# A change to a kernel

A Trainium2 kernel in Tile. Each change is traced through the code before it is run; then its result is given, and at the end why.

## The kernel

This version passes the check below. Parts that the changes do not touch are left out, as marked.

~~~python
import math
from contextlib import ExitStack
import concourse.bass as bass
import concourse.tile as tile
from concourse import mybir
from concourse.masks import make_causal_mask, make_identity
from concourse._compat import with_exitstack
F32 = mybir.dt.float32
BF16 = mybir.dt.bfloat16
I32 = mybir.dt.int32
U32 = mybir.dt.uint32
AF = mybir.ActivationFunctionType
ALU = mybir.AluOpType
AX = mybir.AxisListType
PSUM = bass.MemoryType.PSUM
P = 128
D = 256
# ... lines 18 to 22 left out
CAP = 640
@with_exitstack
def kernel_body(ctx: ExitStack, tc: tile.TileContext, a: dict, out: bass.AP):
    nc = tc.nc
    B = a["x"].shape[0]
    NT = B * P
    HALF = NT // 2
    const = ctx.enter_context(tc.tile_pool(name="const", bufs=1))
    xpool = ctx.enter_context(tc.tile_pool(name="xpool", bufs=1))
    wp = ctx.enter_context(tc.tile_pool(name="weights", bufs=1))
    small = ctx.enter_context(tc.tile_pool(name="small", bufs=4))
    def load(pool, shape, src, name, dtype=F32, eng=None):
        t = pool.tile(shape, dtype, name=name)
        (eng or nc.sync).dma_start(t, src)
        return t
    x_t = []
    x_t.append(load(xpool, [P, D], a["x"][0], "x_0"))
    layer0 = ctx.enter_context(ExitStack())
    mw = layer0.enter_context(tc.tile_pool(name="moe_w", bufs=2, side="right"))
    w0 = layer0.enter_context(tc.tile_pool(name="w0", bufs=1, side="right"))
    attn = ctx.enter_context(ExitStack())
    cpool = attn.enter_context(tc.tile_pool(name="ctxpool", bufs=1))
    prep = ctx.enter_context(ExitStack())
    pw0 = prep.enter_context(tc.tile_pool(name="prep", bufs=1))
    w0f = load(pw0, [P, 4, 2, D], a["w0"].rearrange("(c p) w o -> p w c o", p=P), "w0f")
    for b in range(1, B):
# ... lines 49 to 79 stand in the diff
    nc.vector.tensor_copy(identb, ident)
    ones = const.tile([P, P], F32, name="ones")
    nc.gpsimd.memset(ones, 1.0)
    nhalf = const.tile([P, 1], F32, name="nhalf")
    nc.gpsimd.memset(nhalf, -0.5)
    causal = const.tile([P, P], F32, name="causal")
    make_causal_mask(nc, causal, mask_val=NEG)
    caus = const.tile([P, P], BF16, name="caus")
    nc.vector.tensor_copy(caus, causal)
    causT = const.tile([P, P], BF16, name="causT")
    ones16 = const.tile([P, 2, 32], F32, name="ones16")
    ones8 = const.tile([P, 4, 32], F32, name="ones8")
    for t, per in ((ones16, 2), (ones8, 4)):
        nc.gpsimd.memset(t, 0.0)
        for i in range(per):
            nc.gpsimd.memset(t[:, i, i * 32 // per : (i + 1) * 32 // per], 1.0)
    pick = const.tile([P, 4, P], BF16, name="pick")
    nc.vector.tensor_copy(pick, hm[:, 6:10].unsqueeze(2).to_broadcast([P, 4, P]))
    above = const.tile([P, P], BF16, name="above")
    nc.gpsimd.memset(above, 1.0)
    nc.gpsimd.affine_select(
        above, above, pattern=[[1, P]], compare_op=ALU.is_gt, fill=0.0, base=0, channel_multiplier=-1
    )
    onesb = const.tile([P, P], BF16, name="onesb")
    nc.gpsimd.memset(onesb, 1.0)
    iota8 = const.tile([P, 8], F32, name="iota8")
    nc.gpsimd.iota(iota8, [[1, 8]], base=0, channel_multiplier=0, allow_small_or_imprecise_dtypes=True)
    gv = const.tile([P, B, 8], F32, name="gv")
    oh = const.tile([P, B, 2, 8], F32, name="oh")
    place = const.tile([P, B, 2], U32, name="place")
    free = [const.tile([P, 8], F32, name=f"free_{n}") for n in range(2)]
    nc.gpsimd.memset(free[0], 0.0)
    xs = tc.dram_tile([8 * CAP + 8 * NT, D], F32, name="xs")
# ... lines 113 to 121 left out
    def normalised(dst, src):
        st = small.tile([P, 6], F32, name="st")
# ... lines 124 to 128 left out
        nc.vector.tensor_scalar(dst, src, mv[:, 0:1], rstd, ALU.subtract, ALU.mult)
    evacuations = [0]
    def evacuate(dst, src):
        evacuations[0] += 1
        if evacuations[0] % 2:
            nc.vector.tensor_copy(dst, src)
        else:
            nc.scalar.copy(dst, src)
    def mm(*args, **kw):
        tc.keep_in_program_order(nc.tensor.matmul(*args, **kw))
    def turned(out, src, identity):
        tc.keep_in_program_order(nc.tensor.transpose(out, src, identity))
    def score_pools(st, pairs, singles, ahead=4):
        return dict(
            st=st.enter_context(tc.tile_pool(name="ps_st", bufs=pairs, space=PSUM)),
            o=st.enter_context(tc.tile_pool(name="ps_o", bufs=1, space=PSUM)),
            m=st.enter_context(tc.tile_pool(name="ps_m", bufs=singles, space=PSUM)),
            w=st.enter_context(tc.tile_pool(name="att_w", bufs=2)),
            q=st.enter_context(tc.tile_pool(name="att_q", bufs=ahead)),
            v=st.enter_context(tc.tile_pool(name="att_v", bufs=1)),
            p=st.enter_context(tc.tile_pool(name="att_p", bufs=5)),
        )
    def by_beats(H, lag, score, jobs):
        ends = [n for n, _ in jobs]
        for n in range(min(ends), (B - 1) * H + max(ends) + 1):
            s, t, v = (divmod(n - d, H) if 0 <= n - d < B * H else None for d in (0, lag, lag + 2))
            score["beat"](s, t)
            if v:
                score["sums"](*v)
            for at, job in jobs:
                b, rest = divmod(n - at, H)
                if rest == 0 and 0 <= b < B:
                    job(b)
    def head_columns(pool, keys, heads, name):
        hd = 32 * 4 * (2 if keys == 1 else 1) // heads
        per = 32 // hd
        tiles = []
        for n in range(4):
            t = pool.tile([P, heads // per * keys, per * (32 + hd)], F32, name=f"{name}_{n}")
            nc.gpsimd.memset(t, 0.0)
            tiles.append(t)
# ... lines 170 to 172 left out
    def max_columns(pool, name):
        tiles = []
        for n in range(2):
            t = pool.tile([P, 2, P], BF16, name=f"{name}_{n}")
            nc.gpsimd.memset(t, 0.0)
            tiles.append(t)
        return tiles
    def turned_maxima(pl, nm, parts, per):
        at = parts.rearrange("p c (g n) -> p c g n", g=4)
        rest = nm
        for t in range(3):
            part = at[:, :, :, 4 * t : 4 * t + per]
            nc.vector.tensor_copy(part, rest)
            if t < 2:
                left = pl["w"].tile([P, 2, 4, per], F32, name=f"left{t}")
                nc.vector.tensor_tensor(left, rest, part, ALU.subtract)
                rest = left
        pt = pl["m"].tile([P, 2, P], BF16, name="ps_m")
        for c in range(2):
            turned(pt[:, c, :], parts[:, c, :], identb)
        nmT = pl["w"].tile([P, 2, P], BF16, name="nmT")
        nc.scalar.copy(nmT, pt)
        return nmT
    def divided(pl, o):
        r = pl["w"].tile([P, D], F32, name="r")
        nc.scalar.activation(r, o[:, 1, :], AF.Ln)
        nc.scalar.activation(r, r, AF.Exp, scale=-1.0)
        oT = pl["w"].tile([P, 2, P], F32, name="oT")
        nc.vector.tensor_tensor(oT.rearrange("p c q -> p (c q)"), o[:, 0, :], r, ALU.mult)
        return oT
    def rows_of(g):
        return slice(32 * g, 32 * g + 32)
    def causal_scores(pl, kept, scale=1.0):
        def beat(s, t):
            if t:
                zt, gt = kept[t[0]], 2 * t[1]
                pt = pl["st"].tile([P, 2, 2, 2, P], F32, name="ps_st")
# ... lines 210 to 213 left out
                ps = pl["st"].tile([P, 2, 2, 2, P], F32, name="ps_st")
            for on, dst, mask in ((t, t and pt, causT), (s, s and ps, caus)):
                if on:
                    for g in range(2):
                        mm(
                            dst[:, g].rearrange("p c i t -> p (c i) t"), lhsT=identb,
                            rhs=mask.unsqueeze(1).to_broadcast([P, 4, P]), start=True, stop=False,
                        )
            if t:
                for i in range(2):
                    for g in range(2):
                        mm(
# ... lines 226 to 228 left out
            for c in range(2):
                if t:
                    for g in range(2):
                        mm(
# ... lines 233 to 235 left out
                if s:
                    for i in range(2):
                        for g in range(2):
                            mm(
# ... lines 240 to 242 left out
            if s:
                nc.vector.tensor_reduce(
                    zs["nm"].rearrange("p c g n -> p g c n")[:, gs : gs + 2], ps, AX.X, ALU.max, negate=True
                )
            if t:
                pT = pl["p"].tile([P, 2, 2, 2, P], F32, name="pT")
                nc.scalar.activation(pT, pt, AF.Exp, scale=scale)
                zt.setdefault("pT", []).append(pT)
        def sums(b, i):
            z = kept[b]
            if i == 0:
                z["o"] = pl["o"].tile([P, 2, D], F32, name="ps_o")
            o = z["o"]
            for c in range(2):
                for g in range(4):
                    mm(
# ... lines 259 to 261 left out
            for g in range(4):
                mm(
# ... lines 264 to 266 left out
        return dict(beat=beat, sums=sums)
    def cross_scores(pl, heads, kept):
# ... lines 269 to 274 left out
                pt = pl["st"].tile([P, 2, 2, D], F32, name="ps_st")
# ... lines 276 to 280 left out
                ps = pl["st"].tile([P, 2, 2, D], F32, name="ps_st")
# ... lines 282 to 308 left out
        def sums(b, u):
# ... lines 310 to 315 left out
            first, last = u == 0, u == heads // 2 - 1
# ... lines 317 to 330 left out
            t=st.enter_context(tc.tile_pool(name="ps_t", bufs=2, space=PSUM)),
            o=st.enter_context(tc.tile_pool(name="ps_o", bufs=1, space=PSUM)),
# ... lines 333 to 338 left out
        ps = pl["m"].tile([P, 2, P], F32, name="ps_m")
# ... lines 340 to 343 left out
        tiles = []
# ... lines 345 to 360 left out
    def cross_heads(pl, heads, q, k, v, masked=None):
# ... lines 362 to 366 left out
        first = True
        for j in range(per):
            for g in range(4):
                h = g * per + j
                rows = slice(32 * g, 32 * g + 32)
                ps = pl["s"].tile([P, 2, D], F32, name="ps_s")
                pr = pl["p"].tile([P, 2, D], F32, name="pr")
# ... lines 374 to 389 left out
                for qc in range(2):
                    nc.scalar.activation(
                        pr[:, qc, :], src[:, qc, :], AF.Exp, bias=nm[:, qc, h : h + 1], scale=sign,
                        accum_out=l[:, qc, h : h + 1],
# ... lines 394 to 399 left out
                for kc in range(2):
# ... lines 401 to 404 left out
                    first = False
# ... lines 406 to 442 left out
    ps = pprep.tile([P, 4], F32, name="ps_prep")
    nc.tensor.matmul(ps, lhsT=ones, rhs=asum, start=True, stop=True)
# ... lines 445 to 464 left out
    bias = w0.tile([P, 2, D], F32, name="bias")
# ... lines 466 to 471 left out
    some = const.tile([P, 2], F32, name="some")
# ... lines 473 to 487 left out
    with ExitStack() as st:
# ... lines 489 to 503 left out
        def turned_integers(qb, tag):
# ... lines 505 to 507 left out
            qT = pl["w"].tile([P, 2, P], BF16, name=f"qT_{tag}")
# ... lines 509 to 513 left out
        def step(b):
# ... lines 515 to 522 left out
            sv = small.tile([P, 1], F32, name="sv")
            nc.vector.tensor_mul(sv, isx, wmean[:, 2:3])
            kept[b] = xqT, row, sv
        def project(b):
            xqT, row, sv = kept[b]
# ... lines 528 to 562 left out
        def finish(b):
            oqT, so = kept.pop(b)
            po = pl["m"].tile([P, D], F32, name="ps_m")
            for c in range(2):
                mm(po, lhsT=oqT[:, c, :], rhs=wout[:, c, :], start=(c == 0), stop=(c == 1))
            xn = pl["w"].tile([P, D], F32, name="xn")
            nc.vector.scalar_tensor_tensor(xn, po, so, x_t[b], ALU.mult, ALU.add)
            normalised(x_t[b], xn)
# ... lines 571 to 583 left out
    def gate_turn(pl, b):
# ... lines 585 to 587 left out
        xT = pl["w"].tile([P, 2, P], F32, name="gate_xT")
        nc.scalar.copy(xT, pt)
        gates[b] = xT
    def gate(pl, b):
        xT = gates[b]
        pg = pl["m"].tile([P, 8], F32, name="ps_m")
# ... lines 594 to 598 left out
        nc.vector.tensor_reduce(gm, gw, AX.X, ALU.max, negate=True)
        gs = small.tile([P, 1], F32, name="gs")
        nc.scalar.activation(gw, gw, AF.Exp, bias=gm, accum_out=gs)
# ... lines 602 to 614 left out
    def places(pl, b):
# ... lines 616 to 619 left out
        at = small.tile([P, 8], F32, name="at")
# ... lines 621 to 624 left out
        pf = small.tile([P, 2], F32, name="place_f")
        nc.vector.tensor_reduce(pf, own_at, AX.X, ALU.add)
        past = small.tile([P, 2], F32, name="past")
        nc.vector.tensor_scalar(past, gf, float(NT - CAP), float(8 * CAP), ALU.mult, ALU.add)
        nc.vector.scalar_tensor_tensor(past, pf, float(CAP), past, ALU.is_ge, ALU.mult)
        nc.vector.scalar_tensor_tensor(pf, gf, float(CAP), pf, ALU.mult, ALU.add)
        nc.vector.tensor_tensor(place[:, b, :], pf, past, ALU.add)
        for n in range(2):
            nc.gpsimd.indirect_dma_start(
                out=xs[:, :], out_offset=bass.IndirectOffsetOnAxis(ap=place[:, b, n : n + 1], axis=0), in_=x_t[b],
                in_offset=None,
            )
    def cross_finish(pl, b, oT):
        po = pl["m"].tile([P, D], F32, name="ps_m")
        mm(po, lhsT=xw[:, 5, :], rhs=oT.rearrange("p c q -> p (c q)"), start=True, stop=True)
        xn = pl["w"].tile([P, D], F32, name="xn")
        nc.vector.scalar_tensor_tensor(xn, po, xb[:, 4:5], x_t[b], ALU.add, ALU.add)
        normalised(x_t[b], xn)
    def rope_cross_plain(st):
# ... lines 644 to 647 left out
        def side(b, n, src):
            pab = pl["m"].tile([P, 2, D], F32, name="ps_m")
            for i in range(2):
                mm(pab[:, i, :], lhsT=xw[:, 2 * n + i, :], rhs=src, start=True, stop=True)
            return rotated(pl, pab, n, "wq"[n])
        def queries(b):
            q = side(b, 0, x_t[b])
# ... lines 655 to 660 left out
        def values(b):
            pv = pl["m"].tile([P, 2, P], F32, name="ps_m")
            for kc in range(2):
                mm(pv[:, kc, :], lhsT=ctx_t[b][:, kc * P : (kc + 1) * P], rhs=xw[:, 4, :], start=True, stop=True)
            v = kept[b]["v"] = v8[b % 4]
            nc.vector.tensor_tensor(
                own_columns(v, 8), pv.rearrange("p c (g i d) -> p (c g) i d", g=4, i=4),
                bv2.rearrange("p (g i d) -> p g i d", g=8, i=4), ALU.add,
# ... lines 669 to 673 left out
        def finish(b):
            cross_finish(pl, b, kept.pop(b))
        by_beats(
            8, 10, cross_scores(pl, 16, kept),
            [(19, divide), (9, maxima), (-6, queries), (-5, keys), (4, values), (21, finish),
             (22, lambda b: gate_turn(pl, b)), (23, lambda b: gate(pl, b)), (24, lambda b: places(pl, b))],
        )
    def rope_cross_masked(st):
        pl = attention_pools(st)
        v8 = padded(pl["v"], 16, "v8")
        for b in range(B):
            rot = []
            for n, src in ((0, x_t[b]), (1, ctx_t[b])):
                pab = pl["m"].tile([P, 2, D], F32, name="ps_m")
                nc.tensor.matmul(pab[:, 0, :], lhsT=xw[:, 2 * n, :], rhs=src, start=True, stop=True)
                nc.tensor.matmul(pab[:, 1, :], lhsT=xw[:, 2 * n + 1, :], rhs=src, start=True, stop=True)
                rot.append(rotated(pl, pab, n, "w"))
# ... lines 691 to 694 left out
            for kc in range(2):
                nc.tensor.matmul(
                    pv[:, kc, :], lhsT=ctx_t[b][:, kc * P : (kc + 1) * P], rhs=xw[:, 4, :], start=True, stop=True
                )
            vn = pl["w"].tile([P, 2, P], F32, name="v")
            nc.vector.tensor_tensor(vn, pv, bv2.rearrange("p (c d) -> p c d", c=2), ALU.add)
# ... lines 701 to 706 left out
    taken_out = nc.values_load(n_out[0:1, 0:1], min_val=0, max_val=D * D)
    with tc.If(taken_out == 0) as cmp:
        with ExitStack() as st:
            rope_cross_plain(st)
    with cmp.Else():
        with ExitStack() as st:
            rope_cross_masked(st)
    def experts_by_place():
        with ExitStack() as st:
            hp = st.enter_context(tc.tile_pool(name="moe_h", bufs=2))
            ps_h = st.enter_context(tc.tile_pool(name="ps_h", bufs=2, space=PSUM))
            ps_x = st.enter_context(tc.tile_pool(name="ps_x", bufs=2, space=PSUM))
            ps_e = st.enter_context(tc.tile_pool(name="ps_e", bufs=2, space=PSUM))
            C = CAP // P
            H = CAP // 2
            for e in range(8):
                w1, w2, w3 = load_expert(e)
                xe = hp.tile([P, C, D], F32, name="xe")
                nc.sync.dma_start(xe, xs[e * CAP : (e + 1) * CAP, :].rearrange("(c p) d -> p c d", p=P))
                xT = hp.tile([P, 2, CAP], F32, name="xeT")
                for c0 in range(0, C, 2):
                    n = min(2, C - c0)
                    ps = ps_x.tile([P, 2, 2, P], F32, name="ps_x")
                    for c in range(n):
                        for h in range(2):
                            nc.tensor.transpose(ps[:, h, c, :], xe[:, c0 + c, h * P : (h + 1) * P], ident)
                    nc.vector.tensor_copy(
                        xT[:, :, c0 * P : (c0 + n) * P].rearrange("p h (c t) -> p h c t", c=n), ps[:, :, 0:n, :]
                    )
                h1 = hp.tile([P, 4, CAP], F32, name="h1")
                h2 = hp.tile([P, 4, CAP], F32, name="h2")
                for w, src, dst, parts, layer in ((w1, xT, h1, 2, 0), (w2, h1, h2, 4, 1)):
                    for hc in range(4):
                        ps = ps_h.tile([P, 2, 512], F32, name="ps_h")
# ... lines 741 to 746 left out
                        nc.scalar.activation(
                            dst[:, hc, :].rearrange("p (n t) -> p n t", n=2), ps[:, :, 0:H], AF.Gelu,
                            bias=b12[:, layer, e, hc : hc + 1],
                        )
                ye = hp.tile([P, C, D], F32, name="ye")
# ... lines 752 to 759 left out
    def experts_on_all():
        with ExitStack() as st:
            sp = st.enter_context(tc.tile_pool(name="moe_s", bufs=1))
            hp = st.enter_context(tc.tile_pool(name="moe_h", bufs=2))
            ps_h = st.enter_context(tc.tile_pool(name="ps_h", bufs=4, space=PSUM))
            ps_e = st.enter_context(tc.tile_pool(name="ps_e", bufs=3, space=PSUM))
            xT = sp.tile([P, 2, NT], F32, name="xT")
            for b in range(B):
                ps = ps_e.tile([P, 2, P], F32, name="ps_e")
                for c in range(2):
                    nc.tensor.transpose(ps[:, c, :], x_t[b][:, c * P : (c + 1) * P], ident)
                evacuate(xT[:, :, b * P : (b + 1) * P], ps)
            comb = sp.tile([P, B, 8], F32, name="comb")
            com1 = sp.tile([P, B, 8], F32, name="com1")
            for n, t in ((0, comb), (1, com1)):
                nc.vector.tensor_tensor(t, oh[:, :, n, :], gv[:, :, n : n + 1].to_broadcast([P, B, 8]), ALU.mult)
# ... lines 776 to 780 left out
            TB = min(512, NT)
            for e in range(8):
                w1, w2, w3 = load_expert(e)
                for tb in range(NT // TB):
                    cols = slice(tb * TB, (tb + 1) * TB)
                    h1 = hp.tile([P, 4, TB], F32, name="h1")
                    h2 = hp.tile([P, 4, TB], F32, name="h2")
                    for w, src, dst, parts, layer in ((w1, xT[:, :, cols], h1, 2, 0), (w2, h1, h2, 4, 1)):
                        for hc in range(4):
                            ps = ps_h.tile([P, TB], F32, name="ps_h")
# ... lines 791 to 795 left out
                            nc.scalar.activation(dst[:, hc, :], ps, AF.Gelu, bias=b12[:, layer, e, hc : hc + 1])
                    for s in range(TB // P):
                        b = tb * (TB // P) + s
# ... lines 799 to 803 left out
                        ye = hp.tile([P, D], F32, name="ye")
                        nc.vector.tensor_add(ye, ps, b3[:, e, :])
                        nc.vector.scalar_tensor_tensor(x_t[b], ye, comb[:, b, e : e + 1], x_t[b], ALU.mult, ALU.add)
    most1 = const.tile([P, 1], F32, name="most1")
    nc.vector.tensor_reduce(most1, free[B % 2], AX.X, ALU.max)
    most_i = const.tile([P, 1], I32, name="most_i")
    nc.vector.tensor_copy(most_i, most1)
    fullest = nc.values_load(most_i[0:1, 0:1], min_val=0, max_val=NT)
    with tc.If(fullest <= CAP) as cmp:
        experts_by_place()
    with cmp.Else():
        experts_on_all()
    layer0.close()
    fw = ctx.enter_context(tc.tile_pool(name="ffn_w", bufs=1, side="right"))
    fdn = load(fw, [P, 2, 512], a["f_downT"].rearrange("(c p) e -> p c e", p=P), "fdn")
    fup = load(fw, [P, 4, D], a["f_up"].rearrange("(c p) h -> p c h", p=P), "fup")
    fgw = load(fw, [P, 2, 1024], a["f_gate_w"].rearrange("(c p) i -> p c i", p=P), "fgw")
    fuw = load(fw, [P, 2, 1024], a["f_up_w"].rearrange("(c p) i -> p c i", p=P), "fuw")
    fdw = load(fw, [P, 8, D], a["f_down_w"].rearrange("(c p) h -> p c h", p=P), "fdw")
    with ExitStack() as st:
        pl = score_pools(st, 2, 3, 6)
        v16 = head_columns(pl["v"], 1, 16, "v16")
        nmx = max_columns(pl["v"], "nmx")
# ... lines 827 to 833 stand in the diff
            ye = []
            for n in range(2):
                y = pl["q"].tile([P, D], F32, name=f"y{n}")
                nc.gpsimd.indirect_dma_start(
                    out=y, out_offset=None, in_=ys[:, :],
                    in_offset=bass.IndirectOffsetOnAxis(ap=place[:, b, n : n + 1], axis=0),
                )
                ye.append(y)
            kept[b] = ye
        def combine(b):
            for n, y in enumerate(kept[b]):
                nc.vector.scalar_tensor_tensor(x_t[b], y, gv[:, b, n : n + 1], x_t[b], ALU.mult, ALU.add)
            normalised(x_t[b], x_t[b])
        def latent_turn(b):
            pt = pl["m"].tile([P, 2, P], F32, name="ps_m")
            for c in range(2):
                turned(pt[:, c, :], x_t[b][:, c * P : (c + 1) * P], ident)
            xTb = pl["w"].tile([P, 2, P], F32, name="xTb")
            nc.vector.tensor_copy(xTb, pt)
            qz = pl["q"].tile([P, 2, 2, P], F32, name="qz")
            for i in range(2):
                nc.scalar.activation(qz[:, :, i, :], pt, AF.Copy, scale=hm[:, i : i + 1])
            if b == 0:
                tc.keep_in_program_order(nc.scalar.preload_act_table_set("natural_log_exp_and_others"))
            kept[b] = qz, xTb
        def latent(b):
            qz, xTb = kept[b]
            pc = pl["m"].tile([P, 64], F32, name="ps_m")
            for c in range(2):
                mm(pc, lhsT=xTb[:, c, :], rhs=w1d[:, c, :], start=(c == 0), stop=(c == 1))
# ... lines 864 to 868 left out
        def latent_keys(b):
            qz, ckv = kept[b]
            pt = pl["m"].tile([64, P], F32, name="ps_m")
            turned(pt, ckv, ident)
            ckvT = pl["w"].tile([64, P], F32, name="ckvT")
            nc.scalar.copy(ckvT, pt)
            kept[b] = qz, ckvT
        def operands(b):
            qz, ckvT = kept[b]
            pkv = pl["m"].tile([P, 2, D], F32, name="ps_m")
            for oc in range(2):
                cols = slice(oc * P, (oc + 1) * P)
                mm(pkv[:, 0, cols], lhsT=absT[:, cols], rhs=ckvT, start=True, stop=True)
            mm(pkv[:, 1, :], lhsT=ckvT, rhs=w1uv, start=True, stop=True)
# ... lines 883 to 885 left out
            nc.scalar.copy(own_columns(v, 16), pkv[:, 1, :].rearrange("p (g i d) -> p g i d", g=8, i=2))
# ... lines 887 to 891 left out
        def finish(b):
            oT = kept.pop(b)
            po = pl["m"].tile([P, D], F32, name="ps_m")
            for c in range(2):
                mm(po, lhsT=oT[:, c, :], rhs=w1o[:, c, :], start=(c == 0), stop=(c == 1))
            xn = pl["w"].tile([P, D], F32, name="xn")
            nc.vector.tensor_add(xn, x_t[b], po)
            normalised(x_t[b], xn)
        by_beats(
            2, 3, causal_scores(pl, kept),
            [(6, divide), (2, maxima), (7, finish), (-2, operands), (-3, latent_keys), (-4, latent), (-5, latent_turn),
             (-6, combine), (-8, fetch)],
        )
    with ExitStack() as st:
# ... lines 906 to 908 left out
        kept = {}
        def queries(b):
            z = pl["q"].tile([P, 2, D], F32, name="z")
            for i in range(2):
                nc.gpsimd.tensor_scalar_mul(z[:, i, :], x_t[b], hm[:, i : i + 1])
            kept[b] = dict(qz=z, k=ctx_t[b])
        def values(b):
            pv = pl["m"].tile([P, 2, P], F32, name="ps_m")
            for c in range(2):
                turned(pv[:, c, :], ctx_t[b][:, c * P : (c + 1) * P], ident)
            v = kept[b]["v"] = v16[b % 4]
            nc.scalar.copy(own_columns(v, 16), pv.rearrange("p c (g i d) -> p (c g) i d", g=4, i=2))
        def maxima(b):
            kept[b]["nmT"] = turned_maxima(pl, kept[b]["nm"], nmx[b % 2], 2)
        def finish(b):
            oT = divided(pl, kept.pop(b)["o"])
            xn = pl["w"].tile([P, D], F32, name="xn")
            nc.vector.tensor_add(xn, x_t[b], oT.rearrange("p c q -> p (c q)"))
            normalised(x_t[b], xn)
        by_beats(4, 6, cross_scores(pl, 8, kept), [(11, finish), (5, maxima), (0, values), (-2, queries)])
# ... lines 929 to 1065 stand in the diff
    row = np.arange(P)
    c = row % 8
    mate = row + np.where(c < 2, 2, np.where(c < 4, -2, 0))
    theta = np.float32(1.0) / np.float32(10000.0) ** (np.arange(0, 4, 2, dtype=np.float32) / np.float32(4))
    angle = np.arange(D, dtype=np.float32)[None, :] * theta[c % 2][:, None]
    turn = (c < 4)[:, None]
    sign = np.where(c < 2, -1.0, 1.0).astype(np.float32)[:, None]
    rope = np.stack([np.where(turn, np.cos(angle), 1.0), np.where(turn, sign * np.sin(angle), 0.0)], 1)
    masks = [((row % 32) // 16 == j) * 0.25 for j in range(2)]
    masks += [((row % 32) // 8 == j) / math.sqrt(8.0) for j in range(4)]
    masks += [((row % 32 < 12) & (row % 4 == j)) * 1.0 for j in range(4)]
    wq, wk, wv, wo = (i[f"L0_xattn_w{n}"] for n in "qkvo")
    bq, bk, bo = (i[f"L0_xattn_b{n}"] for n in "qko")
    mask = i["mask_1x1x2048x2048_if1"][0, 0]
    return {
        "x": i["x"],
        "ctx": i["ctx_2048"],
        "mask": mask,
        "maskT": mask.T,
        "head_masks": np.stack(masks, 1).astype(np.float32),
        "head_columns": np.stack([np.tile(m * 4.0, 2) for m in masks[:2]]).astype(np.float32),
        "rope": rope.astype(np.float32),
        "w0": np.stack([i[f"L0_attn_w_{n}"].T for n in "qkvo"], 1),
        "xw": np.stack([wq.T, wq[mate].T, wk.T, wk[mate].T, wv.T, wo.T], 1),
        "xb": np.stack([bq, bq[mate], bk, bk[mate], bo], 1),
        "bv2": np.concatenate([i["L0_xattn_bv"]] * 2),
        "wg": i["L0_ffn_Wg"],
        "bg": i["L0_ffn_bg"],
# ... lines 1094 to 1096 left out
        "b12": np.stack([i[f"L0_ffn_b{n}"].reshape(8, 4, P).transpose(2, 0, 1) for n in (1, 2)], 1),
        "b3": i["L0_ffn_b3"],
        "l1_wqT": i["L1_attn_W_q"].T,
        "l1_wuk": i["L1_attn_W_uk"],
        "l1_wdT": i["L1_attn_Wd_kv"].T,
        "l1_wuvT": i["L1_attn_W_uv"].T,
        "l1_woT": i["L1_attn_W_o"].T,
# ... lines 1104 to 1106 left out
        "f_keys": i["L1_ffn_keys"],
        "f_downT": i["L1_ffn_down_embed"].T,
# ... lines 1109 to 1113 left out
def kernel(**inputs):
# ... lines 1115 to 1119 left out
    for name, v in layouts(inputs).items():
        v = np.ascontiguousarray(v)
        arrays[f"in_{name}_dram"] = v
        args[name] = nc.dram_tensor(
# ... lines 1124 to 1131 left out
~~~

## The check

Each version is built for the chip and then run in the instruction-level simulator with its race detector on. The run must end, and the outputs must be finite and agree with the reference within bounds. A version can fail by a data race, a semaphore race, a deadlock, NaN or inf, wrong values, a read of memory that it has not written, or a refusal by the build. The simulator fills memory that was never written with NaN and refuses most reads of bytes that still belong to an earlier tile. Tile gives a tile its slot at its first write; tiles of one tag take their slots in the order in which the code first writes them, while other ready work may be reordered; a deadlock over slots is found when the kernel is built. The race detector takes semaphore waits and drains, with what follows from them, as order. Queue order serves between TensorE's matmuls and transposes, except in the row-tile case below; on another engine it does not order a compute instruction's write after an earlier compute instruction's read, whatever the distance. It also counts as data races, when nothing orders them, two engines on one PSUM bank and 32-partition quadrant, reads included; two matmuls from different row tiles of one tiling mode into one bank and quadrant; and two Pool instructions in which different Q7 cores both read or both write the same 16 partitions, the cores being counted from each operand's start partition. A wait on an engine's compute instruction covers its earlier compute instructions. Most reads of SBUF or PSUM bytes last written under another tensor's name are refused, padding included.

## Change 1, to the kernel above

~~~diff
--- before.py
+++ after.py
@@ -49,31 +49,33 @@
         x_t.append(load(xpool, [P, D], a["x"][b], f"x_{b}"))
     hm = load(const, [P, 10], a["head_masks"], "hm")
     hcols = load(pw0, [P, 2, D], a["head_columns"].partition_broadcast(P), "hcols")
-    xw = load(wp, [P, 6, P], a["xw"], "xw", eng=nc.gpsimd)
-    xb = load(wp, [P, 5], a["xb"], "xb", eng=nc.gpsimd)
-    bv2 = load(wp, [P, D], a["bv2"].partition_broadcast(P), "bv2", eng=nc.gpsimd)
-    rope = load(wp, [P, 2, D], a["rope"], "rope", eng=nc.gpsimd)
+    xw = load(cpool, [P, 6, P], a["xw"], "xw", eng=nc.gpsimd)
+    xb = load(cpool, [P, 5], a["xb"], "xb", eng=nc.gpsimd)
+    bv2 = load(cpool, [P, D], a["bv2"].partition_broadcast(P), "bv2", eng=nc.gpsimd)
+    rope = load(cpool, [P, 2, D], a["rope"], "rope", eng=nc.gpsimd)
     mk_i = load(pw0, [P, 2, D], a["mask"].rearrange("(c p) k -> p c k", p=P), "mk_i", I32, nc.gpsimd)
     mkT_i = load(pw0, [P, 2, D], a["maskT"].rearrange("(c p) q -> p c q", p=P), "mkT_i", I32, nc.gpsimd)
     ctx_t = [load(cpool, [P, D], a["ctx"][b], f"ctx_{b}", eng=nc.gpsimd) for b in range(B)]
-    wg = load(wp, [P, 2, 8], a["wg"].rearrange("(c p) n -> p c n", p=P), "wg", eng=nc.gpsimd)
-    bg = load(wp, [P, 8], a["bg"].partition_broadcast(P), "bg", eng=nc.gpsimd)
-    b12 = load(wp, [P, 2, 8, 4], a["b12"], "b12", eng=nc.gpsimd)
+    wg = load(cpool, [P, 2, 8], a["wg"].rearrange("(c p) n -> p c n", p=P), "wg", eng=nc.gpsimd)
+    bg = load(cpool, [P, 8], a["bg"].partition_broadcast(P), "bg", eng=nc.gpsimd)
+    b12 = load(cpool, [P, 2, 8, 4], a["b12"], "b12", eng=nc.gpsimd)
     b3 = load(w0, [P, 8, D], a["b3"].rearrange("e d -> (e d)").partition_broadcast(P).rearrange("p (e d) -> p e d", e=8), "b3", eng=nc.gpsimd)
     def load_expert(e):
         w1 = load(mw, [P, 2, 512], a["W1"][e].rearrange("(c p) h -> p c h", p=P), "w1", eng=nc.sync)
         w2 = load(mw, [P, 4, 512], a["W2"][e].rearrange("(c p) h -> p c h", p=P), "w2", eng=nc.sync)
         w3 = load(mw, [P, 4, D], a["W3"][e].rearrange("(c p) h -> p c h", p=P), "w3", eng=nc.sync)
         return w1, w2, w3
-    w1q = load(wp, [P, 2, D], a["l1_wqT"].rearrange("(c p) o -> p c o", p=P), "w1q", eng=nc.gpsimd)
-    w1uk = load(wp, [P, 2, 64], a["l1_wuk"].rearrange("(c p) l -> p c l", p=P), "w1uk", eng=nc.gpsimd)
-    w1d = load(wp, [P, 2, 64], a["l1_wdT"].rearrange("(c p) l -> p c l", p=P), "w1d", eng=nc.gpsimd)
-    w1uv = load(wp, [64, D], a["l1_wuvT"], "w1uv", eng=nc.gpsimd)
-    w1o = load(wp, [P, 2, D], a["l1_woT"].rearrange("(c p) o -> p c o", p=P), "w1o", eng=nc.gpsimd)
+    w1q = load(cpool, [P, 2, D], a["l1_wqT"].rearrange("(c p) o -> p c o", p=P), "w1q", eng=nc.gpsimd)
+    w1uk = load(cpool, [P, 2, 64], a["l1_wuk"].rearrange("(c p) l -> p c l", p=P), "w1uk", eng=nc.gpsimd)
+    w1d = load(cpool, [P, 2, 64], a["l1_wdT"].rearrange("(c p) l -> p c l", p=P), "w1d", eng=nc.gpsimd)
+    w1uv = load(cpool, [64, D], a["l1_wuvT"], "w1uv", eng=nc.gpsimd)
+    w1o = load(cpool, [P, 2, D], a["l1_woT"].rearrange("(c p) o -> p c o", p=P), "w1o", eng=nc.gpsimd)
     gamma = load(wp, [P, 64], a["gamma"].partition_broadcast(P), "gamma", eng=nc.gpsimd)
     beta = load(wp, [P, 64], a["beta"].partition_broadcast(P), "beta", eng=nc.gpsimd)
     fq = load(wp, [P, 2, P], a["f_wq"].rearrange("(c p) o -> p c o", p=P), "fq", eng=nc.gpsimd)
-    fkeys = load(wp, [64, 2, 64], a["f_keys"].rearrange("t d k -> d t k"), "fkeys", eng=nc.gpsimd)
+    fkeys = wp.tile([P, 2, 64], F32, name="fkeys")
+    for hf in range(2):
+        nc.gpsimd.dma_start(fkeys[hf * 64 : (hf + 1) * 64], a["f_keys"].rearrange("t d k -> d t k"))
     ident = const.tile([P, P], F32, name="ident")
     make_identity(nc, ident)
     identb = const.tile([P, P], BF16, name="identb")
@@ -827,7 +829,7 @@
         ps = pl["m"].tile([64, D], F32, name="ps_m")
         for c in range(2):
             nc.tensor.matmul(ps, lhsT=w1uk[:, c, :], rhs=w1q[:, c, :], start=(c == 0), stop=(c == 1))
-        absT = const.tile([64, D], F32, name="absT")
+        absT = cpool.tile([64, D], F32, name="absT")
         nc.vector.tensor_copy(absT, ps)
         kept = {}
         def fetch(b):
@@ -929,137 +931,246 @@
     attn.close()
     with ExitStack() as st:
         sp = st.enter_context(tc.tile_pool(name="ffn_s", bufs=1))
-        hp = st.enter_context(tc.tile_pool(name="ffn_h", bufs=2))
+        gp = st.enter_context(tc.tile_pool(name="ffn_g", bufs=3))
         ap = st.enter_context(tc.tile_pool(name="ffn_a", bufs=3))
         ps_h = st.enter_context(tc.tile_pool(name="ps_f", bufs=4, space=PSUM))
         ps_t = st.enter_context(tc.tile_pool(name="ps_x", bufs=2, space=PSUM))
         ps_o = st.enter_context(tc.tile_pool(name="ps_y", bufs=2, space=PSUM))
+        first = st.enter_context(ExitStack())
+        hp = first.enter_context(tc.tile_pool(name="ffn_h", bufs=2))
+        NR = B // 2
+        TB = min(512, NT)
         xT = sp.tile([P, 2, NT], F32, name="fxT")
-        for b in range(B):
+        eT = sp.tile([P, 4, NT], F32, name="eT")
+        rt = sp.tile([P, NR, 2, 2, 64], F32, name="rt")
+        counts = sp.tile([P, NR, 2, 3], F32, name="counts")
+        def turn_block(b):
             ps = ps_t.tile([P, 2, P], F32, name="ps_x")
             for c in range(2):
-                nc.tensor.transpose(ps[:, c, :], x_t[b][:, c * P : (c + 1) * P], ident)
+                turned(ps[:, c, :], x_t[b][:, c * P : (c + 1) * P], ident)
             evacuate(xT[:, :, b * P : (b + 1) * P], ps)
-        qT = sp.tile([64, 2, HALF, 2], F32, name="fqT")
-        QB = min(512, HALF)
-        for t in range(2):
-            for r0 in range(0, HALF, QB):
-                for hf in range(2):
-                    ps = ps_h.tile([64, QB], F32, name="ps_f")
-                    for c in range(2):
-                        nc.tensor.matmul(
-                            ps, lhsT=fq[:, c, hf * 64 : (hf + 1) * 64], rhs=xT[:, c, t * HALF + r0 : t * HALF + r0 + QB],
-                            start=(c == 0), stop=(c == 1),
-                        )
-                    evacuate(qT[:, t, r0 : r0 + QB, hf], ps)
-        sv = sp.tile([P, B, 2, 8], F32, name="sv")
-        si = sp.tile([P, B, 2, 8], U32, name="si")
-        for T in range(B):
-            ps = ps_t.tile([P, 2, 64], F32, name="ps_x")
+        def route(R):
+            pq = ps_o.tile([P, 2, P], F32, name="ps_y")
             for t in range(2):
-                nc.tensor.matmul(
-                    ps[:, t, :], lhsT=qT[:, t, 64 * T : 64 * T + 64, :].rearrange("d r h -> d (r h)"),
-                    rhs=fkeys[:, t, :], start=True, stop=True,
+                tok = slice((t * NR + R) * P, (t * NR + R + 1) * P)
+                for c in range(2):
+                    mm(pq[:, t, :], lhsT=fq[:, c, :], rhs=xT[:, c, tok], start=(c == 0), stop=(c == 1))
+            q = hp.tile([P, 2, P], F32, name="fq_T")
+            nc.scalar.copy(q, pq)
+            return q
+        def score(R, q):
+            ps = ps_t.tile([P, 2, 2, 64], F32, name="ps_x")
+            for hf in range(2):
+                rows = slice(hf * 64, hf * 64 + 64)
+                for t in range(2):
+                    mm(ps[:, hf, t, :], lhsT=q[rows, t, :], rhs=fkeys[rows, t, :], start=True, stop=True)
+            nc.scalar.copy(rt[:, R], ps)
+        def best(R):
+            sv = hp.tile([P, 2, 2, 8], F32, name="sv")
+            for hf in range(2):
+                for t in range(2):
+                    nc.vector.max(sv[:, hf, t, :], rt[:, R, hf, t, :])
+            al = hp.tile([P, 2, 8, 8], F32, name="al")
+            nc.vector.tensor_tensor(
+                al, sv[:, :, 0, :].unsqueeze(3).to_broadcast([P, 2, 8, 8]),
+                sv[:, :, 1, :].unsqueeze(2).to_broadcast([P, 2, 8, 8]), ALU.add,
+            )
+            sc = hp.tile([P, 2, 8], F32, name="sc")
+            for hf in range(2):
+                nc.vector.max(sc[:, hf, :], al[:, hf].rearrange("p i j -> p (i j)"))
+            return sv, al, sc
+        def weights(R, sv, al, sc):
+            all512 = [P, 2, 8, 64]
+            S = hp.tile(all512, F32, name="S", bufs=1)
+            nc.vector.tensor_tensor(
+                S, rt[:, R, :, 0, 0:8].unsqueeze(3).to_broadcast(all512),
+                rt[:, R, :, 1, :].unsqueeze(2).to_broadcast(all512), ALU.add,
+            )
+            top = hp.tile([P, 2], F32, name="top")
+            nc.vector.tensor_scalar_mul(top, sc[:, :, 0], -1.0)
+            w8 = hp.tile([P, 2, 8], F32, name="w8")
+            wl = hp.tile([P, 2, 64], F32, name="wl")
+            ex = hp.tile([P, 2, 512], F32, name="ex")
+            z = hp.tile([P, 2], F32, name="z")
+            for hf in range(2):
+                one = top[:, hf : hf + 1]
+                nc.scalar.activation(w8[:, hf, :], sc[:, hf, :], AF.Exp, bias=one, accum_out=z[:, hf : hf + 1])
+                nc.scalar.activation(wl[:, hf, :], al[:, hf].rearrange("p i j -> p (i j)"), AF.Exp, bias=one)
+                nc.scalar.activation(ex[:, hf, :], S[:, hf].rearrange("p a b -> p (a b)"), AF.Exp, bias=one)
+            rz = hp.tile([P, 2], F32, name="rz")
+            nc.vector.reciprocal(rz, z)
+            si = hp.tile([P, 2, 8], U32, name="si")
+            for hf in range(2):
+                nc.vector.max_index(si[:, hf, :], sv[:, hf, 0, :], rt[:, R, hf, 0, :])
+            own = hp.tile([P, 2, 8], F32, name="own")
+            nc.vector.tensor_copy(own, si)
+            nc.vector.tensor_scalar(own, own, 7.5, None, ALU.is_lt)
+            m = hp.tile([P, 2, 8, 8], F32, name="m64")
+            nc.vector.tensor_tensor(
+                m, al, sc[:, :, 7:8].unsqueeze(3).to_broadcast([P, 2, 8, 8]), ALU.is_ge
+            )
+            mo = hp.tile([P, 2, 8, 8], F32, name="mo")
+            nc.vector.tensor_tensor(mo, m, own.unsqueeze(3).to_broadcast([P, 2, 8, 8]), ALU.mult)
+            nc.vector.tensor_reduce(counts[:, R, :, 0], m.rearrange("p h i j -> p h (i j)"), AX.X, ALU.add)
+            nc.vector.tensor_reduce(counts[:, R, :, 1], mo.rearrange("p h i j -> p h (i j)"), AX.X, ALU.add)
+            nc.vector.tensor_tensor(m, m, mo, ALU.subtract)
+            nc.vector.tensor_tensor(m.rearrange("p h i j -> p h (i j)"), m.rearrange("p h i j -> p h (i j)"), wl, ALU.mult)
+            rest = hp.tile([P, 2], F32, name="rest")
+            nc.vector.tensor_reduce(rest, m.rearrange("p h i j -> p h (i j)"), AX.X, ALU.add)
+            E = hp.tile([P, 2, 512], F32, name="E")
+            for hf in range(2):
+                M = hp.tile([P, 512], F32, name="M", bufs=1)
+                nc.vector.tensor_scalar(
+                    M, S[:, hf].rearrange("p a b -> p (a b)"), sc[:, hf, 7:8], None, ALU.is_ge
                 )
-            rt = hp.tile([P, 2, 64], F32, name="rt")
-            nc.scalar.copy(rt, ps)
-            for t in range(2):
-                nc.vector.max(sv[:, T, t, :], rt[:, t, :])
-                nc.vector.max_index(si[:, T, t, :], sv[:, T, t, :], rt[:, t, :])
-        al = sp.tile([P, B, 8, 8], F32, name="al")
-        nc.vector.tensor_tensor(
-            al, sv[:, :, 0, :].unsqueeze(3).to_broadcast([P, B, 8, 8]),
-            sv[:, :, 1, :].unsqueeze(2).to_broadcast([P, B, 8, 8]), ALU.add,
-        )
-        sf = sp.tile([P, B, 2, 8], F32, name="sf")
-        nc.vector.tensor_copy(sf, si)
-        nc.vector.tensor_scalar_mul(sf[:, :, 0, :], sf[:, :, 0, :], 64.0)
-        ai = sp.tile([P, B, 8, 8], F32, name="ai")
-        nc.vector.tensor_tensor(
-            ai, sf[:, :, 0, :].unsqueeze(3).to_broadcast([P, B, 8, 8]),
-            sf[:, :, 1, :].unsqueeze(2).to_broadcast([P, B, 8, 8]), ALU.add,
-        )
-        nc.vector.tensor_scalar_min(ai, ai, 511.0)
-        sc = sp.tile([P, B, 8], F32, name="sc")
-        pk = sp.tile([P, B, 8], U32, name="pk")
-        for T in range(B):
-            af = al[:, T].rearrange("p i j -> p (i j)")
-            nc.vector.max(sc[:, T, :], af)
-            nc.vector.max_index(pk[:, T, :], sc[:, T, :], af)
-        pf = sp.tile([P, B, 8], F32, name="pf")
-        nc.vector.tensor_copy(pf, pk)
-        pw = sp.tile([P, B, 8], F32, name="pw")
-        nc.vector.tensor_tensor(pw, sc, sc[:, :, 0:1].to_broadcast([P, B, 8]), ALU.subtract)
-        nc.scalar.activation(pw, pw, AF.Exp)
-        pr = sp.tile([P, B], F32, name="pr")
-        nc.vector.tensor_reduce(pr, pw, AX.X, ALU.add)
-        nc.vector.reciprocal(pr, pr)
-        nc.vector.tensor_tensor(pw, pw, pr.unsqueeze(2).to_broadcast([P, B, 8]), ALU.mult)
-        iota = sp.tile([P, 512], F32, name="iota")
-        nc.gpsimd.iota(iota, [[1, 512]], base=0, channel_multiplier=0, allow_small_or_imprecise_dtypes=True)
-        io64 = iota[:, 0:64].unsqueeze(1).to_broadcast([P, 8, 64])
-        eT = sp.tile([P, 4, NT], F32, name="eT")
-        for T in range(B):
-            eq = hp.tile([P, 8, 64], F32, name="eq")
-            nc.vector.tensor_tensor(eq, pf[:, T, :].unsqueeze(2).to_broadcast([P, 8, 64]), io64, ALU.is_equal)
-            nc.vector.tensor_tensor(
-                eq, eq, ai[:, T].rearrange("p i j -> p (i j)").unsqueeze(1).to_broadcast([P, 8, 64]), ALU.mult
-            )
-            ix = hp.tile([P, 8], F32, name="ix")
-            nc.vector.tensor_reduce(ix, eq, AX.X, ALU.add)
-            sums = []
-            for n, eng in ((0, nc.vector), (4, nc.gpsimd)):
-                acc = hp.tile([P, 512], F32, name=f"acc{n}")
-                for m in range(4):
-                    oh = acc if m == 0 else ap.tile([P, 512], F32, name="oh")
-                    nc.vector.tensor_scalar(
-                        oh, iota, ix[:, n + m : n + m + 1], pw[:, T, n + m : n + m + 1], ALU.is_equal, ALU.mult
-                    )
-                    if m:
-                        eng.tensor_tensor(acc, acc, oh, ALU.add)
-                sums.append(acc)
-            nc.vector.tensor_add(sums[0], sums[0], sums[1])
+                none = hp.tile([P, 512], BF16, name="none", bufs=1)
+                nc.scalar.activation(none, M, AF.Copy, accum_out=counts[:, R, hf, 2:3])
+                nc.vector.scalar_tensor_tensor(E[:, hf, :], M, rz[:, hf : hf + 1], ex[:, hf, :], ALU.mult, ALU.mult)
+                nc.vector.scalar_tensor_tensor(
+                    E[:, hf, 511:512], rest[:, hf : hf + 1], rz[:, hf : hf + 1], E[:, hf, 511:512], ALU.mult, ALU.add
+                )
+            return E
+        def turn_weights(R, hf, E):
             ps = ps_t.tile([P, 4, P], F32, name="ps_x")
             for ec in range(4):
-                nc.tensor.transpose(ps[:, ec, :], sums[0][:, ec * P : (ec + 1) * P], ident)
-            nc.scalar.copy(eT[:, :, T * P : (T + 1) * P], ps)
-        TB = min(512, NT)
-        for tb in range(NT // TB):
+                turned(ps[:, ec, :], E[:, ec * P : (ec + 1) * P], ident)
+            nc.scalar.copy(eT[:, :, bass.ds(2 * R * P + hf, P, step=2)], ps)
+        def gate_up(tb, ic):
             cols = slice(tb * TB, (tb + 1) * TB)
-            gT = hp.tile([P, 8, TB], F32, name="gT", bufs=1)
-            for ic in range(8):
-                pg = ps_h.tile([P, TB], F32, name="ps_f")
-                pu = ps_h.tile([P, TB], F32, name="ps_f")
-                for w, pd in ((fgw, pg), (fuw, pu)):
-                    for c in range(2):
-                        nc.tensor.matmul(
-                            pd, lhsT=w[:, c, ic * P : (ic + 1) * P], rhs=xT[:, c, cols], start=(c == 0), stop=(c == 1)
-                        )
-                g = ap.tile([P, TB], F32, name="g")
-                nc.scalar.activation(g, pg, AF.Silu)
-                nc.vector.tensor_mul(gT[:, ic, :], g, pu)
-            aT = hp.tile([P, 4, TB], F32, name="aT", bufs=1)
+            pg = ps_h.tile([P, TB], F32, name="ps_f")
+            pu = ps_h.tile([P, TB], F32, name="ps_f")
+            for w, pd in ((fgw, pg), (fuw, pu)):
+                for c in range(2):
+                    mm(pd, lhsT=w[:, c, ic * P : (ic + 1) * P], rhs=xT[:, c, cols], start=(c == 0), stop=(c == 1))
+            g = ap.tile([P, TB], F32, name="g")
+            tc.keep_in_program_order(nc.scalar.activation(g, pg, AF.Silu))
+            if ic == 0:
+                gTs[tb] = gp.tile([P, 8, TB], F32, name="gT")
+            nc.vector.tensor_mul(gTs[tb][:, ic, :], g, pu)
+        gTs = {}
+        items = [(tb, ic) for tb in range(NT // TB) for ic in range(8)]
+        def some_gate_up(n):
+            for _ in range(min(n, len(items))):
+                gate_up(*items.pop(0))
+        state = {}
+        for R in range(NR):
+            for b in (R, NR + R):
+                turn_block(b)
+            if R:
+                score(R - 1, state.pop(("q", R - 1)))
+            state["q", R] = route(R)
+            if R:
+                state["b", R - 1] = best(R - 1)
+        score(NR - 1, state.pop(("q", NR - 1)))
+        state["b", NR - 1] = best(NR - 1)
+        E = {}
+        for R in range(NR + 1):
+            if R < NR:
+                E[R] = weights(R, *state.pop(("b", R)))
+            some_gate_up(3)
+            if R:
+                for hf in range(2):
+                    turn_weights(R - 1, hf, E[R - 1][:, hf, :])
+        odd = sp.tile([P, NR, 2], F32, name="odd")
+        nc.vector.tensor_tensor(odd, counts[:, :, :, 0], counts[:, :, :, 2], ALU.add)
+        nc.vector.tensor_tensor(odd, odd, counts[:, :, :, 1], ALU.subtract)
+        odds = sp.tile([P, 1], F32, name="odds")
+        nc.vector.tensor_reduce(odds, odd.rearrange("p r h -> p (r h)"), AX.X, ALU.add)
+        nc.vector.tensor_scalar_add(odds, odds, -8.0 * 2 * NR)
+        ps = ps_o.tile([P, 1], F32, name="ps_y")
+        mm(ps, lhsT=ones, rhs=odds, start=True, stop=True)
+        n_equal = sp.tile([P, 1], I32, name="n_equal")
+        nc.vector.tensor_copy(n_equal, ps)
+        equal = nc.values_load(n_equal[0:1, 0:1], min_val=0, max_val=P * NR * 2 * 1024)
+        def chosen_one_by_one(st):
+            ep = st.enter_context(tc.tile_pool(name="equal", bufs=1))
+            iota = ep.tile([P, 512], F32, name="iota")
+            nc.gpsimd.iota(iota, [[1, 512]], base=0, channel_multiplier=0, allow_small_or_imprecise_dtypes=True)
+            io64 = iota[:, 0:64].unsqueeze(1).to_broadcast([P, 8, 64])
+            for R in range(NR):
+                for hf in range(2):
+                    sv = ep.tile([P, 2, 8], F32, name="sv1")
+                    si = ep.tile([P, 2, 8], U32, name="si1")
+                    for t in range(2):
+                        nc.vector.max(sv[:, t, :], rt[:, R, hf, t, :])
+                        nc.vector.max_index(si[:, t, :], sv[:, t, :], rt[:, R, hf, t, :])
+                    al = ep.tile([P, 8, 8], F32, name="al1")
+                    nc.vector.tensor_tensor(
+                        al, sv[:, 0, :].unsqueeze(2).to_broadcast([P, 8, 8]),
+                        sv[:, 1, :].unsqueeze(1).to_broadcast([P, 8, 8]), ALU.add,
+                    )
+                    sf = ep.tile([P, 2, 8], F32, name="sf1")
+                    nc.vector.tensor_copy(sf, si)
+                    nc.vector.tensor_scalar_mul(sf[:, 0, :], sf[:, 0, :], 64.0)
+                    ai = ep.tile([P, 8, 8], F32, name="ai1")
+                    nc.vector.tensor_tensor(
+                        ai, sf[:, 0, :].unsqueeze(2).to_broadcast([P, 8, 8]),
+                        sf[:, 1, :].unsqueeze(1).to_broadcast([P, 8, 8]), ALU.add,
+                    )
+                    nc.vector.tensor_scalar_min(ai, ai, 511.0)
+                    sc = ep.tile([P, 8], F32, name="sc1")
+                    pk = ep.tile([P, 8], U32, name="pk1")
+                    af = al.rearrange("p i j -> p (i j)")
+                    nc.vector.max(sc, af)
+                    nc.vector.max_index(pk, sc, af)
+                    pf = ep.tile([P, 8], F32, name="pf1")
+                    nc.vector.tensor_copy(pf, pk)
+                    pw = ep.tile([P, 8], F32, name="pw1")
+                    nc.vector.tensor_tensor(pw, sc, sc[:, 0:1].to_broadcast([P, 8]), ALU.subtract)
+                    nc.scalar.activation(pw, pw, AF.Exp)
+                    pr = ep.tile([P, 1], F32, name="pr1")
+                    nc.vector.tensor_reduce(pr, pw, AX.X, ALU.add)
+                    nc.vector.reciprocal(pr, pr)
+                    nc.vector.tensor_tensor(pw, pw, pr.to_broadcast([P, 8]), ALU.mult)
+                    eq = ep.tile([P, 8, 64], F32, name="eq1")
+                    nc.vector.tensor_tensor(eq, pf.unsqueeze(2).to_broadcast([P, 8, 64]), io64, ALU.is_equal)
+                    nc.vector.tensor_tensor(
+                        eq, eq, ai.rearrange("p i j -> p (i j)").unsqueeze(1).to_broadcast([P, 8, 64]), ALU.mult
+                    )
+                    ix = ep.tile([P, 8], F32, name="ix1")
+                    nc.vector.tensor_reduce(ix, eq, AX.X, ALU.add)
+                    acc = ep.tile([P, 512], F32, name="acc1")
+                    for k in range(8):
+                        oh1 = acc if k == 0 else eq.rearrange("p k j -> p (k j)")
+                        nc.vector.tensor_scalar(oh1, iota, ix[:, k : k + 1], pw[:, k : k + 1], ALU.is_equal, ALU.mult)
+                        if k:
+                            nc.vector.tensor_tensor(acc, acc, oh1, ALU.add)
+                    turn_weights(R, hf, acc)
+        with tc.If(equal > 0) as cmp:
+            with ExitStack() as st2:
+                chosen_one_by_one(st2)
+        first.close()
+        hp = st.enter_context(tc.tile_pool(name="ffn_b", bufs=2))
+        def down(tb):
+            cols = slice(tb * TB, (tb + 1) * TB)
+            aT = hp.tile([P, 4, TB], F32, name="aT")
             for ec in range(4):
                 ps = ps_h.tile([P, TB], F32, name="ps_f")
                 for c in range(2):
-                    nc.tensor.matmul(
-                        ps, lhsT=fdn[:, c, ec * P : (ec + 1) * P], rhs=xT[:, c, cols], start=(c == 0), stop=(c == 1)
-                    )
+                    mm(ps, lhsT=fdn[:, c, ec * P : (ec + 1) * P], rhs=xT[:, c, cols], start=(c == 0), stop=(c == 1))
                 g = ap.tile([P, TB], F32, name="g")
                 nc.scalar.activation(g, ps, AF.Silu)
                 nc.vector.tensor_mul(aT[:, ec, :], g, eT[:, ec, cols])
+            return aT
+        def finish(tb, aT):
             for s in range(TB // P):
                 b = tb * (TB // P) + s
                 tok = slice(s * P, (s + 1) * P)
                 po = ps_o.tile([P, D], F32, name="ps_y")
                 for ic in range(8):
-                    nc.tensor.matmul(po, lhsT=gT[:, ic, tok], rhs=fdw[:, ic, :], start=(ic == 0), stop=False)
+                    mm(po, lhsT=gTs[tb][:, ic, tok], rhs=fdw[:, ic, :], start=(ic == 0), stop=False)
                 for ec in range(4):
-                    nc.tensor.matmul(po, lhsT=aT[:, ec, tok], rhs=fup[:, ec, :], start=False, stop=(ec == 3))
+                    mm(po, lhsT=aT[:, ec, tok], rhs=fup[:, ec, :], start=False, stop=(ec == 3))
                 xn = hp.tile([P, D], F32, name="fxn")
                 nc.vector.tensor_add(xn, x_t[b], po)
                 normalised(x_t[b], xn)
                 nc.sync.dma_start(out[b], x_t[b])
+        aTs = [down(0)]
+        for tb in range(NT // TB):
+            if tb + 1 < NT // TB:
+                some_gate_up(8 if tb + 2 >= NT // TB else 0)
+                aTs.append(down(tb + 1))
+            finish(tb, aTs[tb])
 def layouts(inputs):
     import numpy as np
     i = {k: np.asarray(v) for k, v in inputs.items()}
~~~

### Trace

1. The diff, hunk by hunk.
- Setup: `xw` to `b12` and `w1q` to `w1o` move from `wp` to `cpool`. `fkeys` becomes [128,2,64], filled by two DMAs of 64 partitions each.
- Latent stage: `absT` moves from `const` to `cpool`.
- FFN pools: `ffn_g` (bufs=3) is new. `ffn_h` sits in an inner stack `first`. PSUM stays `ps_f` 4, `ps_x` 2, `ps_y` 2.
- Router: `turn_block`, `route`, `score`, `best`, `weights` and `turn_weights` replace the old chain. `rt`, `counts` and `eT` are single tiles.
- Gate/up: `gate_up` writes `gT` (tag in `ffn_g`, 16 KiB each), `g` (bufs=3) and `ps_f`. It is issued three items at a time inside the router loop.
- Fallback: `tc.If(equal > 0)` around `chosen_one_by_one`, then `first.close()`.
- Tail: `down`, `finish`, pool `ffn_b`.

2. Moved weights: does anything read `cpool` tiles after `attn.close()`? The new FFN code names `fq`, `fkeys`, `fdn`, `fup`, `fgw`, `fuw`, `fdw`, `ident`, `ones` and `x_t`. `fq` and `fkeys` are in `wp`, the f-weights in `fw`, and `ident` and `ones` in `const`. `normalised` prints no use of a moved tile. `absT` is last used in `operands`, before the close. Closed.

3. `fkeys`: both halves 0..63 and 64..127 are written by `fkeys[hf * 64 : (hf + 1) * 64]` from a [64,2,64] source. In `score`, `q[rows, t, :]` and `fkeys[rows, t, :]` start at the same partition, 0 or 64. Operands match.

4. PSUM size: 4 + 2 + 2 = 8 banks. `ps_x` of [P,4,P] F32 is 2048 bytes, `ps_y` of [P,2,P] is 1024, `ps_f` at TB=512 is 2048. Each fits one bank.

5. Row tiles in `score`: `ps = ps_t.tile([P, 2, 2, 64], ...)` is 1024 bytes, so all four products go into one bank.
- For hf=0 the contraction lies on partitions 0..63, for hf=1 on 64..127. These are two row tiles of the 64-row mode.
- Each output covers all 128 partitions, so all four quadrants are shared.
- Does `mm` order them? It wraps `tc.keep_in_program_order`, which is queue order, and queue order does not serve across these two row tiles. The Trainium skill's PSUM page says that two TensorE writes from different row tiles of one tiling mode into one bank × quadrant collide.
- No wait stands between `mm` hf=0,t=1 and `mm` hf=1,t=0. This is a data race, met when the version is simulated.

6. Block counts. `B` comes from `a["x"].shape[0]` and its value is not printed. `CAP = 640` against `fullest <= CAP`, with two choices per token over eight experts, suits NT=2048 (mean 512 per expert). The tail's `8 if tb + 2 >= NT // TB else 0` holds back a last block of eight items while three `gT` buffers serve the others, which also suits four blocks. Taking B=16: NT=2048, TB=512, NT // TB = 4, NR=8, `items` has 32 entries.

7. `gT` slots with B=16. The loop is `for R in range(NR + 1)`, nine trips, and `some_gate_up(3)` stands outside the `if R < NR`.
- R=0 pops (0,0),(0,1),(0,2).
- R=2 pops (0,6),(0,7),(1,0), so `gTs[1]` gets the second slot.
- R=5 pops (1,7),(2,0),(2,1), so `gTs[2]` gets the third slot.
- R=7 pops items 21..23, ending with (2,7). That makes 24 items and three full tiles.
- R=8 pops items 24..26: (3,0),(3,1),(3,2). At (3,0), `if ic == 0` makes a fourth `gT`, first written by `nc.vector.tensor_mul(gTs[tb][:, ic, :], g, pu)`.

8. Can that first write get a slot? The fourth tile of a three-slot tag needs `gTs[0]` released. Its last readers are `mm(po, lhsT=gTs[tb][:, ic, tok], ...)` in `finish(0, ...)`, after the `tc.If` and after `down(0)` and `down(1)`.

9. Could reordering bring `finish(0)` forward past the blocked multiply?
- PE runs in program order through `mm`. Item 24 takes two `ps_f` slots; its `pg` slot is freed by Silu, but its `pu` is held by the blocked multiply.
- Item 25 takes the other two and frees one. Item 26 takes the two freed slots and frees one. PE is not yet stuck.
- `g` has bufs=3: g24, g25 and g26 are all held, since their multiplies write the same unplaced `gTs[3]`.
- `down(0)` then writes a fourth `g` with `nc.scalar.activation(g, ps, AF.Silu)`, which needs g24 released. Without it there is no `aT`, and `finish(0)` cannot reach its `aT` matmuls.
- The `gT` matmuls of `finish(0)` also stand behind `down(0)` and `down(1)` in PE order. `down(0)` has four `ps_f` tiles whose releases wait on that Silu, and only one slot is free.
So multiply 24 waits for `finish(0)`, `finish(0)` for `down`, and `down` for multiply 24. The `tc.If` adds a second barrier, since instructions outside do not interleave with the block. The cycle is closed.

10. Threshold: the cycle needs 3·(NR+1) > 24 together with a fourth block, so B ≥ 16. With B=8 there are 16 items over two blocks and it does not arise.

11. Other ring tags. `E` (bufs=2): `E[R+1]` is written after `turn_weights(R-1)` has been issued, so a slot is free. `fq_T` (bufs=2) is read by `score(R-1)` before `route(R)`. `sv`, `al` and `sc` with two slots: `best(R-1)` precedes `best(R)`, but `state["b", R]` is kept for every R from 0 to NR−1 before the first `weights`.

12. That last point needs working out. Loop one and the line after it call `best` NR=8 times, creating eight `sv`, eight `al` and eight `sc` tiles from `hp` with bufs=2. Their readers in `weights` (`max_index` on `sv`, `Exp` on `al`, `is_ge` against `sc`) all stand in the second loop.
- `best(2)` first writes a third `sv` and needs `best(0)`'s released, that is, `weights(0)` done.
- Can `weights(0)` run early? It reads `rt[:, 0]`, `sv`, `al` and `sc`, all ready, and nothing printed keeps Vector work in program order. Its exponentials and multiplies depend on nothing from a later R. `E`, `S`, `M` and the small tags are free for R=0 and R=1.
- `weights(2)` needs E[0] released by `turn_weights(0)`, whose transposes are kept in PE order after `score(NR-1)`. `best` does not gate PE: `score` writes `rt`, which is unringed. PE therefore passes through loop one without waiting for `best`, and the ring drains. This one is slack, not a cycle.

13. Space: 48 KiB of `gT`, 32 of `eT`, 16 of `fxT`, 8 of `rt`, 32 of f-weights and 16 of `x_t`, plus `ffn_h`, come near the 208 KiB limit. Several `const` allocations are left out and B is not printed, so the total cannot be formed.

14. Weighing. Two faults stand: the slot cycle on the fourth `gT` (certain for B ≥ 16, found while the kernel is built) and the row-tile collision in `score` (any B, found only in simulation). The build comes first, so the forecast is a deadlock over slots. If B is smaller, the data race would be met instead.

Verdict before the run: it deadlocks (chance of passing: 4 in 100).

### Result

The version deadlocked.

~~~text
DeadlockException: Deadlock detected!
Tile gT_23440 (needed by I-23441, InstTensorTensor from kernel.py::1049) is waiting for a slot of tag 'gT' (without tag= or offset=, a tile's tag is its name) of pool 'ffn_g' (bufs=3); all of that tag's slots are held by gT_22822, gT_22997, gT_23241.
Tile ps_f_24378 (needed by I-24379, InstMatmult from kernel.py::140) is waiting for a slot of tag 'ps_f' (without tag= or offset=, a tile's tag is its name) of pool 'ps_f' (bufs=4); all of that tag's slots are held by ps_f_23433, ps_f_23443, ps_f_23452, ps_f_24372.
Tile g_24375 (needed by I-24376, InstActivation from kernel.py::1152) is waiting for a slot of tag 'g' (without tag= or offset=, a tile's tag is its name) of pool 'ffn_a' (bufs=3); all of that tag's slots are held by g_23438, g_23448, g_23457.
If the tiles on a line above must be live at the same time, raise bufs= for their tag or give some of them another tag.
  line 1239, in kernel: with tile.TileContext(nc) as tc:
~~~

## Trying a fix

Steps 7 to 9 found this: gT_23440 is item (3,0)'s tile, its three holders are blocks 0 to 2, and g_24375 and ps_f_24378 are `down`'s waiting tiles. The ninth trip must issue nothing. Step 5's shared bank in `score` is mended too.

~~~diff
--- before.py
+++ after.py
@@ -960,10 +960,10 @@
             return q
         def score(R, q):
-            ps = ps_t.tile([P, 2, 2, 64], F32, name="ps_x")
             for hf in range(2):
+                ps = ps_t.tile([P, 2, 64], F32, name="ps_x")
                 rows = slice(hf * 64, hf * 64 + 64)
                 for t in range(2):
-                    mm(ps[:, hf, t, :], lhsT=q[rows, t, :], rhs=fkeys[rows, t, :], start=True, stop=True)
-            nc.scalar.copy(rt[:, R], ps)
+                    mm(ps[:, t, :], lhsT=q[rows, t, :], rhs=fkeys[rows, t, :], start=True, stop=True)
+                nc.scalar.copy(rt[:, R, hf], ps)
         def best(R):
             sv = hp.tile([P, 2, 2, 8], F32, name="sv")
@@ -1068,5 +1068,5 @@
             if R < NR:
                 E[R] = weights(R, *state.pop(("b", R)))
-            some_gate_up(3)
+            some_gate_up(3 if R < NR else 0)
             if R:
                 for hf in range(2):
~~~

Eight trips issue 24 items, three full `gT` tiles. The tail issues block 3 at tb=2, after `finish(0)`, which frees a slot. In `score` each row tile now has its own bank, and a bank is reused only after the ScalarE copy. PSUM stays at eight banks. The rest is SBUF space, near the limit and partly unprinted, and values not yet compared; neither is changed by the patch. Chance of passing: 77 in 100.

The patched version passed the check.

The run confirms the patch in the simulator, not on a chip: ordering ends, and `score` raises no race. It cures the slot cycle; the `score` hunk was not run alone, and no run showed that race. What goes is the overlap of the ninth trip's three items with the last `turn_weights` calls. The counts assume an unprinted B=16; at B=24, twelve trips would issue 36 items, so that call needs a bound by blocks. The tail, which issues eight items in one trip only, would then have to issue the other blocks too. "The ninth trip must issue nothing" asks more than the cycle does: by step 9's counts, one or two items there would still leave `down` a `g` slot and `ps_f` slots. That was not run.

## Why change 1 failed

The deciding rule is that a tile gets its slot at its first write, as the check says, and that a slot comes back only after the earlier tile's last use. Before the change, `gT` had one slot, but each block's multiplies and its reads by `po` stood in one trip of `tb`, ahead of the next block's first write.

A second rule, also the check's, which this run did not reach, is that queue order does not serve between matmuls from different row tiles of one tiling mode into one bank and quadrant. The old `qT` and `fkeys` began at partition 0, so one row tile wrote the bank.

On a chip. The build stops while the instructions are being ordered, so no program exists and nothing reaches a chip.

The trace in hindsight. Steps 7 to 9 decided it, and the message bears out their slot counts.

Step 9 errs in one clause, "The `tc.If` adds a second barrier": `down(0)`, beyond the block, already held a `ps_f` slot, so the block stopped nothing.

Step 6 guessed B=16. The message supports it, since exactly three items wait before `down`. Step 12's doubt is settled too: ordering got past the router, and no `sv`, `al` or `sc` is listed. One clause of it is loose: `S` and `M` have `bufs=1`, so they are not free for R=0 and R=1 at once, and each new tile waits for the readers of the one before it, which does not change the conclusion.

Step 5's race in `score` was never met, since the build stopped first. The patched version lacks the shared bank, so its pass does not test that step. Step 13's total rested on left-out lines; the pass shows that the patched version fits.

To carry over. When work is interleaved into another loop, multiply items per trip by the true number of trips, a trailing drain trip included, and compare it with what the ring holds before the first release. Then check whether that release stands behind work that needs slots held by the blocked items.
